# A change to a kernel

A Trainium2 kernel in raw Bass. Each change is traced through the code before it is run; then its result is given, and at the end why.

## The inputs

From the reference program:

~~~python
kernel_name = 'mk_sandwich_d1_jaxref_r8_0aab4e'
~~~

The reference program's inputs, by name, type and shape:

~~~text
L0_attn_input_states: float32 [4, 512, 512]
L0_attn_in_proj_w: float32 [18560, 512]
L0_attn_conv_w: float32 [10240, 1, 4]
L0_attn_conv_b: float32 [10240]
L0_attn_dt_bias: float32 [128]
L0_attn_A_log: float32 [128]
L0_attn_D: float32 [128]
L0_attn_norm_w: float32 [8192]
L0_attn_out_w: float32 [512, 8192]
L0_ffn_gate_w: float32 [8, 512]
L0_ffn_base_w: float32 [512, 512]
L0_ffn_base_b: float32 [512]
L0_ffn_lora_A: float32 [8, 16, 512]
L0_ffn_lora_B: float32 [8, 512, 16]
~~~

## The kernel

This version passes the check below. Parts that the changes do not touch are left out, as marked.

~~~python
from contextlib import ExitStack
import concourse.bass as bass
from concourse import mybir
F32 = mybir.dt.float32
F32R = mybir.dt.float32r
BF16 = mybir.dt.bfloat16
U32 = mybir.dt.uint32
ALU = mybir.AluOpType
ACT = mybir.ActivationFunctionType
P = 128
BATCH, SEQ, HID = 4, 512, 512
TOKENS = BATCH * SEQ
TILES = TOKENS // P
HEADS, HD, NS, GROUPS = 128, 64, 128, 8
HG = HEADS // GROUPS
HH = HG // 2
GW = HG * HD
HW = HH * HD
INTER = HEADS * HD
TAPS = 4
KT = HID // P
UT = 256
CU = UT // P
UNITS = TOKENS // UT
XC = GW // P
CT = XC + 2
GI = CU * 2
ITEMS = CT + GI
STEPS = CU * 2
PAR = CT * (TAPS + 1) + XC
NARR = 5
WPIECES = CT + 2 * KT + XC
EPS = 1e-5
E, TOPK, RANK = 8, 2, 16
ER = E * RANK
SCALING = 32.0 / 16.0
DT, WDL, EC, CUM, DD = range(NARR)
def phase_inputs(nc, a, dr):
    with ExitStack() as ctx:
        def sb(name, shape, dt=F32):
            return ctx.enter_context(nc.sbuf_tensor(name, shape, dt))
        def pb(name):
            return ctx.enter_context(nc.psum_tensor(name, [P, 512], F32))
        def sem(name):
            return ctx.enter_context(nc.semaphore(name))
# ... lines 46 to 61 left out
        W = GROUPS * TILES * HG
# ... lines 63 to 103 left out
        NB = W // 512
# ... lines 105 to 142 left out
            def _(pool):
                pool.memset(zero[:, :], 0.0).then_inc(zeroed, 1)
                pool.memset(ident[:, :], 0.0).then_inc(consts, 1)
                pool.memset(incl[:, :], 1.0).then_inc(consts, 1)
                pool.memset(rest[:, :], 1.0).then_inc(consts, 1)
                pool.wait_ge(consts, 4)
                pool.affine_select(out=ident[:, :], in_=ident[:, :], compare_op=ALU.not_equal, fill=1.0,
                                   base=0, pattern=[[-1, P]], channel_multiplier=1).then_inc(consts, 1)
                pool.affine_select(out=incl[:, :], in_=incl[:, :], compare_op=ALU.is_ge, fill=0.0,
                                   base=0, pattern=[[1, P]], channel_multiplier=-1).then_inc(consts, 1)
                pool.affine_select(out=rest[:, :], in_=rest[:, :], compare_op=ALU.is_gt, fill=0.0,
                                   base=0, pattern=[[-1, P]], channel_multiplier=1).then_inc(consts, 1)
                with pool.Fori(0, TILES // 2) as n:
                    for i in range(2):
                        pool.wait_ge(stat, 4 * n + 2 * i + 2)
                        pool.tensor_tensor(rstd[:, i, :], mv[:, i, 1:2], eps_t[:, :], ALU.add).then_inc(var_eps, 1)
                        pool.wait_ge(var_eps, 2 * n + i + 1)
                        pool.tensor_tensor(rstd[:, i, :], rstd[:, i, :], mhalf[:, :], ALU.pow).then_inc(rstd_done, 1)
# ... lines 161 to 237 left out
            def _(act):
                with act.Fori(0, TILES // 2) as n:
                    for i in range(2):
                        act.wait_ge(turned, 2 * n + i + 1)
                        act.wait_ge(xt_out[i], 16 * n)
                        act.activation(xhl[:, i, 0, :, :].rearrange("p k t -> p (k t)"), pT[i][:, :],
                                       ACT.Copy).then_inc(hi_done, 1)
                act.wait_ge(v, 1)
                act.activation(e[:, :], e[:, :], ACT.Exp, scale=-1.0).then_inc(s, 1)
                act.wait_ge(v, 2)
                act.activation(ln[:, :], u[:, :], ACT.Ln).then_inc(s, 1)
                act.activation(a_b[:, :], alog_b[:, :], ACT.Exp).then_inc(s, 1)
                act.wait_ge(cum_t, NB)
                act.activation(tok[:, :, EC, :], cum[:, :].rearrange("p (n h) -> p n h", h=HG),
                               ACT.Exp).then_inc(s, 1)
                for n in range(NB):
                    act.wait_ge(cum_mm, NB)
                    last = act.activation(u[:, n * 512:(n + 1) * 512], pRn[n], ACT.Exp)
                last.then_inc(s, 1)
# ... lines 257 to 287 left out
def phase_mixer(nc, a, dr):
    with ExitStack() as ctx:
        def sb(name, shape, dt=F32):
            return ctx.enter_context(nc.sbuf_tensor(name, shape, dt))
        def pb(name):
            return ctx.enter_context(nc.psum_tensor(name, [P, 512], F32))
        def sem(name):
            return ctx.enter_context(nc.semaphore(name))
        Wc = sb("Wc", [P, 2, CT, KT, P], F32R)
# ... lines 297 to 301 left out
        xT = sb("xT", [P, 2, 2, KT, UT], F32R)
        hsT = sb("hsT", [P, 2, XC, UT])
        bcT = sb("bcT", [P, 2, 2, UT])
        pre = sb("pre", [P, 2, TAPS - 1 + UT])
        conv = sb("conv", [P, 2, UT])
# ... lines 307 to 312 left out
        S = sb("S", [P, STEPS, HH, P])
# ... lines 314 to 331 left out
        pA = [pb("pA0"), pb("pA1")]
# ... lines 333 to 346 left out
        def step_n(q, s, k):
            return 2 * STEPS * q + STEPS * s + k + 1
        def item_n(q, s, i):
            return 2 * ITEMS * q + ITEMS * s + i + 1
        def conv_n(q, s, j):
            return 2 * CT * q + CT * s + j + 1
        def chunk_n(q, s, c):
            return 2 * CU * q + CU * s + c + 1
        def unit_n(q, s):
            return 2 * q + s + 1
        def earlier(unit, k=0):
            return k > 0 or unit[1] == 1 or not isinstance(unit[0], int) or unit[0] > 0
        def has_inter(s, k):
            return not (s == 0 and k < 2)
        def has_state(s, k):
            return not (s == 1 and k >= 2)
        def inter_n(q, s, k):
            return 6 * q + STEPS * s + k - 1
        def state_n(q, s, k):
            return 6 * q + STEPS * s + k + 1
        def decay_n(q, s, k):
            return 4 * q + STEPS * s + k - 1
        def head_bc(t):
            return t.unsqueeze(2).broadcast_to([P, HH, HD])
        def by_head(t):
            return t.rearrange("p (h d) -> p h d", h=HH)
# ... lines 373 to 375 left out
        def slots(eng, body):
            body(None, (0, 0), 0, 0, False)
            with eng.Fori(0, GROUPS - 1) as g:
                with eng.Fori(0, BATCH - 1) as v:
                    q = g * BATCH + v
                    body((q, 0), (q, 1), g, v, False)
                    body((q, 1), (q + 1, 0), g, v, False)
                q = g * BATCH + BATCH - 1
                body((q, 0), (q, 1), g, BATCH - 1, True)
                body((q, 1), (q + 1, 0), g, BATCH - 1, True)
            g = GROUPS - 1
            with eng.Fori(0, BATCH - 1) as v:
                q = v + g * BATCH
                body((q, 0), (q, 1), g, v, False)
                body((q, 1), (q + 1, 0), g, v, False)
            q = GROUPS * BATCH - 1
            body((q, 0), (q, 1), g, BATCH - 1, False)
            body((q, 1), None, g, BATCH - 1, False)
        def w_n(g, p):
            return WPIECES * g + p + 1
        with nc.Block() as block:
            @block.sync
            def _(sp):
                def weights(g, p, free):
                    if free is not None:
                        sp.wait_ge(w_lo, free)
                    if p < CT:
                        src = a["wc"][bass.ds(g * CT + p, 1), :, :].rearrange("o p n -> (o p) n")
                    elif p < CT + 2 * KT:
                        src = a["wg"][bass.ds(g * 2 * KT + p - CT, 1), :, :].rearrange("o p n -> (o p) n")
                    else:
                        src = a["wo"][bass.ds(g * XC + p - CT - 2 * KT, 1), :, :].rearrange("o p n -> (o p) n")
                    sp.dma_start(raw[:, p % 2, :], src).then_inc(w_in[p % 2], 16)
# ... lines 409 to 412 left out
                def load_tok(g, b, s):
                    sp.dma_start(tok[:, s, :, :, :].rearrange("p c a h -> p (c a h)"),
                                 dr["tok_f"][bass.ds(g * UNITS + 2 * b + s, 1)]
                                 .rearrange("o p n -> (o p) n")).then_inc(tok_in[s], 16)
                def load_cum(g, b, s, k):
                    row = g * TILES * HG + (b * 4 + 2 * s + k // 2) * HG + (k % 2) * HH
                    sp.dma_start(S[:, k, :, :].rearrange("p h i -> p (h i)"),
                                 dr["cum"][bass.ds(row, HH), :].rearrange("h i -> (h i)")
                                 .partition_broadcast(P)).then_inc(cum_in[k], 16)
                def load_acc(w, v, c):
                    q, s = w
                    if earlier(w):
                        sp.wait_ge(acc_out[c], 32 * q + 16 * s)
                    sp.dma_start(acc[:, c, :], dr["acc"][bass.ds(4 * v + 2 * s + c, 1)]
                                 .rearrange("o p n -> (o p) n")).then_inc(acc_in[c], 16)
# ... lines 428 to 432 left out
                def body(w, u, g, v, reload):
# ... lines 434 to 448 left out
                    if u is not None and not final:
                        sp.wait_ge(item, item_n(u[0], u[1], -1))
                        load_xt(v + 1 if has_next else 0, s)
                    if u is not None:
                        if earlier(w):
                            sp.wait_ge(g_ok, step_n(q, s, -1))
                        load_tok(ug, ub, 1 - s)
                    first = 0 if s == 0 else CT
                    if reload:
                        for p in range(first, first + 2):
                            weights(g + 1, p, w_n(g + 1, p - 2))
                    for c in range(CU):
                        load_acc(w, v, c)
                    for k in range(STEPS):
                        if u is not None:
                            sp.wait_ge(intra, step_n(q, s, k))
                            load_cum(ug, ub, 1 - s, k)
                        if reload:
                            for p in [(), (2, 3), (4, 5, 6), (7, 8, 9)][k]:
                                if s == 0 or p < 2 * KT:
                                    weights(g + 1, first + p, w_n(g + 1, first + p - 2))
                        if k == 3:
# ... lines 471 to 479 left out
            def _(pe):
                def project(u, i, g, fresh):
                    q, s = u
                    if i == 0:
                        pe.wait_ge(xt_in[s], 16 * q + 16)
                    if fresh:
                        pe.wait_ge(w_lo, w_n(g, i if i < CT else CT + KT * (1 + min(i - CT, 1)) - 1))
                    if earlier(u, i // 2):
                        pe.wait_ge(taken, item_n(q, s, i - 2))
                    A = pA[i % 2]
                    n = 0
                    for k in range(KT):
                        for wl, xl in ((0, 0), (0, 1), (1, 0)):
                            if i < CT:
                                mm = pe.matmul(A[:, 0:UT], Wc[:, wl, i, k, :], xT[:, s, xl, k, :],
                                               start=(n == 0), stop=(n == 3 * KT - 1))
                            else:
                                half, c = (i - CT) % 2, (i - CT) // 2
                                mm = pe.matmul(A[:, :], xT[:, s, xl, k, c * P:(c + 1) * P],
                                               Wg[:, wl, k, half * HW:(half + 1) * HW],
                                               start=(n == 0), stop=(n == 3 * KT - 1))
                            n += 1
                    mm.then_inc(item, 1)
                def turn_x(w, k):
                    q, s = w
                    if k == 0:
                        pe.wait_ge(silued, conv_n(q, s, 5))
                    if k == 1:
                        pe.wait_ge(silued, conv_n(q, s, CT - 1))
                    if earlier(w, k):
                        pe.wait_ge(x_copied, step_n(q, s, k - 1))
                    for j in range(4):
                        mm = pe.transpose(pX[:, j * P:(j + 1) * P],
                                          hsT[:, s, (k % 2) * 4 + j, (k // 2) * P:(k // 2 + 1) * P], ident[:, :])
                    mm.then_inc(turned, 1)
                def score(w):
                    q, s = w
                    pe.wait_ge(silued, conv_n(q, s, 1))
                    if earlier(w):
                        pe.wait_ge(state_ok, state_n(q, s, -1) if s == 1 else 6 * q)
                    for c in range(CU):
                        part = slice(c * P, (c + 1) * P)
                        pe.matmul(pS[:, c * P:(c + 1) * P], bcT[:, s, 0, part], bcT[:, s, 1, part],
                                  start=True, stop=True)
                    for c in range(CU):
                        part = slice(c * P, (c + 1) * P)
                        mm = pe.transpose(pS[:, (CU + c) * P:(CU + c + 1) * P], bcT[:, s, 0, part], ident[:, :])
                    mm.then_inc(bg, 1)
                def scan(w, k):
                    q, s = w
                    pe.wait_ge(xdt_ok, step_n(q, s, k))
                    pe.wait_ge(s_ok, step_n(q, s, k))
                    if earlier(w, k):
                        pe.wait_ge(y_ok, step_n(q, s, k - 1))
                    for h in range(HH):
                        mm = pe.matmul(pY[:, h * HD:(h + 1) * HD], S[:, k, h, :], xdt[:, h * HD:(h + 1) * HD],
                                       start=True, stop=True)
                    mm.then_inc(intra, 1)
                    if has_inter(s, k):
                        pe.wait_ge(state_ok, state_n(q, s, k - 2))
                        half = (k % 2) * HW
                        pe.matmul(pI[:, :], bcT[:, s, 1, (k // 2) * P:(k // 2 + 1) * P],
                                  state[:, half:half + HW], start=True, stop=True).then_inc(inter, 1)
                    if has_state(s, k):
                        pe.wait_ge(xw_ok, state_n(q, s, k))
                        if k == 0:
                            pe.wait_ge(bgc, unit_n(q, s))
                        else:
                            pe.wait_ge(state_ok, state_n(q, s, k - 1))
                        pe.matmul(pS[:, :], Bt[:, k // 2, :], xw[:, :], start=True, stop=True).then_inc(states, 1)
                def turn_g(w, k):
                    q, s = w
                    pe.wait_ge(g_ok, step_n(q, s, k))
                    if earlier(w, k):
                        pe.wait_ge(g_lo, step_n(q, s, k - 1))
                    for j in range(4):
                        mm = pe.transpose(pG[:, j * P:(j + 1) * P], gg[:, j * P:(j + 1) * P], ident[:, :])
                    mm.then_inc(g_turned, 1)
                def output(w, g, k):
                    q, s = w
                    if s == 0 and k < 2:
                        pe.wait_ge(w_lo, w_n(g, CT + 2 * KT + 4 * k + 3))
                    if k % 2 == 0 and earlier(w, k):
                        pe.wait_ge(acc_ok, chunk_n(q, s, k // 2 - 1))
                    pe.wait_ge(g_lo, step_n(q, s, k))
                    n = 0
                    for j in range(4):
                        for gl, wl in ((0, 0), (0, 1), (1, 0)):
                            mm = pe.matmul(pO[:, :], gT[:, gl, j, :], Wo[:, wl, (k % 2) * 4 + j, :],
                                           start=(k % 2 == 0 and n == 0), stop=(k % 2 == 1 and n == 11))
                            n += 1
                    mm.then_inc(o_mm, 1)
                def body(w, u, g, v, reload):
                    fresh = u is not None and u[1] == 0 and (w is None or reload)
                    ug = g if w is None else g + 1
                    def items(*which):
                        if u is not None:
                            for i in which:
                                project(u, i, ug, fresh)
                    if w is None:
                        items(*range(CT))
                        score(u)
                        items(CT)
                        turn_x(u, 0)
                        items(CT + 1, CT + 2, CT + 3)
                        return
                    scan(w, 0)
                    turn_x(w, 1)
                    items(0, 1, 2)
                    scan(w, 1)
                    turn_x(w, 2)
                    turn_g(w, 0)
                    items(3, 4)
                    output(w, g, 0)
                    scan(w, 2)
                    turn_x(w, 3)
                    turn_g(w, 1)
                    items(5, 6)
                    output(w, g, 1)
                    scan(w, 3)
                    turn_g(w, 2)
                    items(7, 8)
                    output(w, g, 2)
                    items(9)
                    turn_g(w, 3)
                    if u is not None:
                        score(u)
                    items(10)
                    if u is not None:
                        turn_x(u, 0)
                    output(w, g, 3)
                    items(11, 12, 13)
                pe.wait_ge(consts, 4)
                slots(pe, body)
            @block.scalar
            def _(act):
                def split(g, p, used):
                    act.wait_ge(w_in[p % 2], 16 * (WPIECES // 2 * g + p // 2 + 1))
                    if used is not None:
                        act.wait_ge(*used)
                    if p < CT:
                        act.activation(Wc[:, 0, p, :, :].rearrange("p k c -> p (k c)"), raw[:, p % 2, :],
                                       ACT.Copy).then_inc(w_hi, 1)
                    elif p < CT + 2 * KT:
                        half, k = divmod(p - CT, KT)
                        act.activation(Wg[:, 0, k, half * HW:(half + 1) * HW], raw[:, p % 2, :],
                                       ACT.Copy).then_inc(w_hi, 1)
                    else:
                        j = p - CT - 2 * KT
                        act.wait_ge(par_ok, g + 1)
                        act.activation(Wo[:, 0, j, :], raw[:, p % 2, :], ACT.Copy,
                                       scale=par[:, CT * (TAPS + 1) + j:CT * (TAPS + 1) + j + 1]).then_inc(w_hi, 1)
                def take(u, i):
                    q, s = u
                    act.wait_ge(item, item_n(q, s, i))
                    if i >= CT:
                        half, c = (i - CT) % 2, (i - CT) // 2
                        if earlier(u):
                            act.wait_ge(g_ok, step_n(q, s, 2 * c + half) - STEPS)
                        act.activation(sgate[:, c, half * HW:(half + 1) * HW], pA[i % 2][:, :],
                                       ACT.Silu).then_inc(taken, 1)
                        return
                    if earlier(u, i // 2):
                        act.wait_ge(conved, conv_n(q, s, i - 2))
                    act.activation(pre[:, i % 2, TAPS - 1:], pA[i % 2][:, 0:UT], ACT.Copy).then_inc(taken, 1)
                def silu(u, j):
                    q, s = u
                    act.wait_ge(conved, conv_n(q, s, j))
                    out = bcT[:, s, j, :] if j < 2 else hsT[:, s, j - 2, :]
                    act.activation(out, conv[:, j % 2, :], ACT.Silu).then_inc(silued, 1)
                def copy_x(w, k):
                    q, s = w
                    act.wait_ge(turned, step_n(q, s, k))
                    if earlier(w, k):
                        act.wait_ge(xD_ok, step_n(q, s, k - 1))
                    act.activation(xtok[:, :], pX[:, :], ACT.Copy).then_inc(x_copied, 1)
                def relu(w, k):
                    q, s = w
                    if k == 0:
                        act.wait_ge(tok_in[s], 16 * q + 16)
                    act.wait_ge(cum_in[k], 32 * q + 16 * s + 16)
                    if has_inter(s, k) and has_state(s, k):
                        act.activation(cdec[:, k, :], S[:, k, :, P - 1], ACT.Copy).then_inc(cum_last, 1)
                        act.wait_ge(cum_last, decay_n(q, s, k))
                    for h in range(HH):
                        n = (k % 2) * HH + h
                        last = act.activation(S[:, k, h, :], S[:, k, h, :], ACT.Relu, scale=-1.0,
                                              bias=tok[:, s, k // 2, CUM, n:n + 1])
                    last.then_inc(relued, 1)
                def decay(w, k):
                    q, s = w
                    act.wait_ge(relued, step_n(q, s, k))
                    if has_inter(s, k) and has_state(s, k):
                        act.activation(cdec[:, k, :], cdec[:, k, :], ACT.Exp).then_inc(cdec_ok, 1)
                    act.activation(S[:, k, :, :], S[:, k, :, :], ACT.Exp, scale=-1.0).then_inc(exped, 1)
                def square(w, k):
                    q, s = w
                    act.wait_ge(g_ok, step_n(q, s, k))
                    act.activation(sq[:, :], gg[:, :], ACT.Square, scale=GW ** -0.5,
                                   accum_out=ss[:, k:k + 1]).then_inc(squared, 1)
                def hi(w, k):
                    q, s = w
                    act.wait_ge(g_turned, step_n(q, s, k))
                    if earlier(w, k):
                        act.wait_ge(o_mm, step_n(q, s, k - 1))
                    act.activation(gT[:, 0, :, :].rearrange("p j t -> p (j t)"), pG[:, :],
                                   ACT.Copy).then_inc(g_hi, 1)
                def body(w, u, g, v, reload):
                    def proj(*which):
                        if u is not None:
                            for i in which:
                                take(u, i)
                                if 1 <= i <= CT:
                                    silu(u, i - 1)
                    def new_weights(*which):
                        for p in which:
                            if reload and w[1] == 0:
                                split(g + 1, p, (item, item_n(u[0], u[1], p)))
                            elif reload and p < 2 * KT:
                                split(g + 1, CT + p, (item, item_n(w[0], w[1], ITEMS - 1)))
                    if w is None:
                        for p in range(CT):
                            split(0, p, None)
                            if p >= 1:
                                take(u, p - 1)
                            if p >= 2:
                                silu(u, p - 2)
                        take(u, CT - 1)
                        silu(u, CT - 2)
                        silu(u, CT - 1)
                        for p in range(CT, WPIECES):
                            split(0, p, None)
                        for k in range(STEPS):
                            relu(u, k)
                        for k in range(STEPS):
                            decay(u, k)
                        copy_x(u, 0)
                        for i in range(CT, ITEMS):
                            take(u, i)
                        return
                    copy_x(w, 1)
                    proj(0, 1, 2)
                    copy_x(w, 2)
                    new_weights(0)
                    hi(w, 0)
                    square(w, 0)
                    if u is not None:
                        relu(u, 0)
                    proj(3, 4)
                    new_weights(1, 2)
                    copy_x(w, 3)
                    hi(w, 1)
                    square(w, 1)
                    if u is not None:
                        relu(u, 1)
                    proj(5, 6)
                    new_weights(3, 4)
                    hi(w, 2)
                    square(w, 2)
                    if u is not None:
                        relu(u, 2)
                    proj(7, 8)
                    new_weights(5, 6)
                    proj(9)
                    new_weights(7)
                    if u is not None:
                        silu(u, CT - 1)
                        relu(u, 3)
                    hi(w, 3)
                    square(w, 3)
                    if u is not None:
                        for k in range(STEPS):
                            decay(u, k)
                        copy_x(u, 0)
                        take(u, CT)
                    new_weights(8)
                    if u is not None:
                        take(u, CT + 1)
                    new_weights(9)
                    if u is not None:
                        take(u, CT + 2)
                    if reload and w[1] == 1:
                        for p in range(CT + 2 * KT, WPIECES):
                            split(g + 1, p, (o_mm, step_n(w[0], 1, 3)))
                    if u is not None:
                        take(u, CT + 3)
                slots(act, body)
            @block.vector
            def _(dve):
                def split(g, p):
                    dve.wait_ge(w_hi, w_n(g, p))
                    if p < CT:
                        dst = Wc[:, :, p, :, :].rearrange("p l k c -> p l (k c)")
                    elif p < CT + 2 * KT:
                        half, k = divmod(p - CT, KT)
                        dst = Wg[:, :, k, half * HW:(half + 1) * HW]
                    else:
                        j = p - CT - 2 * KT
                        n = CT * (TAPS + 1) + j
                        dve.scalar_tensor_tensor(out=Wo[:, 1, j, :], in0=raw[:, p % 2, :], scalar=par[:, n:n + 1],
                                                 in1=Wo[:, 0, j, :].bitcast(F32), op0=ALU.mult,
                                                 op1=ALU.subtract).then_inc(w_lo, 1)
                        return
                    dve.tensor_sub(dst[:, 1, :], raw[:, p % 2, :], dst[:, 0, :].bitcast(F32)).then_inc(w_lo, 1)
                def convolve(u, j):
                    q, s = u
                    b = j % 2
                    n = conv_n(q, s, j - 1)
                    tp = lambda x: par[:, j * (TAPS + 1) + x:j * (TAPS + 1) + x + 1]
                    dve.wait_ge(taken, item_n(q, s, j))
                    if earlier(u, j // 2):
                        dve.wait_ge(silued, conv_n(q, s, j - 2))
                    dve.tensor_copy(pre[:, b, 0:TAPS - 1],
                                    zero3[:, :] if s == 0 else tails[:, j, :]).then_inc(pre_ok, 1)
                    dve.tensor_scalar(conv[:, b, :], pre[:, b, TAPS - 1:], tp(TAPS - 1), tp(TAPS),
                                      ALU.mult, ALU.add).then_inc(tap, 1)
                    dve.wait_ge(pre_ok, n + 1)
                    for t in range(TAPS - 1):
                        dve.wait_ge(tap, (TAPS - 1) * n + t + 1)
                        ins = dve.scalar_tensor_tensor(out=conv[:, b, :], in0=pre[:, b, t:t + UT], scalar=tp(t),
                                                       in1=conv[:, b, :], op0=ALU.mult, op1=ALU.add)
                        if t < TAPS - 2:
                            ins.then_inc(tap, 1)
                        elif s == 0:
                            dve.tensor_copy(tails[:, j, :], pre[:, b, UT:UT + TAPS - 1]).then_inc(conved, 1)
                        else:
                            ins.then_inc(conved, 1)
                def mask_scores(w):
                    q, s = w
                    dve.wait_ge(bg, unit_n(q, s))
                    dve.tensor_tensor(Gm[:, :, :], pS[:, 0:CU * P].rearrange("p (c i) -> p c i", c=CU),
                                      mask[:, :].unsqueeze(1).broadcast_to([P, CU, P]), ALU.mult)
                    dve.tensor_copy(Bt[:, :, :].rearrange("p c n -> p (c n)"),
                                    pS[:, CU * P:2 * CU * P]).then_inc(bgc, 1)
                def scores(w, k):
                    q, s = w
                    if k == 0:
                        dve.wait_ge(bgc, unit_n(q, s))
                    dve.wait_ge(exped, step_n(q, s, k))
                    dve.tensor_tensor(S[:, k, :, :], S[:, k, :, :],
                                      Gm[:, k // 2, :].unsqueeze(1).broadcast_to([P, HH, P]),
                                      ALU.mult).then_inc(s_ok, 1)
                def sums(w, k):
                    q, s = w
                    if earlier(w, k):
                        dve.wait_ge(g_ok, step_n(q, s, k - 1))
                    dve.wait_ge(xD_ok, step_n(q, s, k))
                    dve.wait_ge(intra, step_n(q, s, k))
                    ins = dve.tensor_tensor(ya[:, :], pY[:, :], xD[:, :], ALU.add)
                    if has_inter(s, k):
                        dve.wait_ge(inter, inter_n(q, s, k))
                        ins = dve.tensor_tensor(by_head(yb[:, :]), by_head(pI[:, :]),
                                                head_bc(tok_of(s, k, EC)), ALU.mult)
                    ins.then_inc(y_ok, 1)
                def update(w, k):
                    q, s = w
                    if not has_state(s, k):
                        return
                    half = slice((k % 2) * HW, (k % 2) * HW + HW)
                    dve.wait_ge(states, state_n(q, s, k))
                    if has_inter(s, k):
                        dve.wait_ge(decayed, decay_n(q, s, k))
                        dve.tensor_tensor(state[:, half], pS[:, :], state[:, half], ALU.add).then_inc(state_ok, 1)
                    else:
                        dve.tensor_copy(state[:, half], pS[:, :]).then_inc(state_ok, 1)
                def lo(w, k):
                    q, s = w
                    dve.wait_ge(g_hi, step_n(q, s, k))
                    dve.tensor_sub(gT[:, 1, :, :].rearrange("p j t -> p (j t)"), pG[:, :],
                                   gT[:, 0, :, :].rearrange("p j t -> p (j t)").bitcast(F32)).then_inc(g_lo, 1)
                def accumulate(w, c):
                    q, s = w
                    dve.wait_ge(o_mm, step_n(q, s, 2 * c + 1))
                    dve.wait_ge(r_ok, chunk_n(q, s, c))
                    dve.wait_ge(acc_in[c], 32 * q + 16 * s + 16)
                    dve.scalar_tensor_tensor(out=acc[:, c, :], in0=pO[:, :], scalar=rv[:, c:c + 1],
                                             in1=acc[:, c, :], op0=ALU.mult, op1=ALU.add).then_inc(acc_ok, 1)
                def body(w, u, g, v, reload):
                    def conv(*which):
                        if u is not None:
                            for j in which:
                                convolve(u, j)
                    def new_weights(*which):
                        for p in which:
                            if reload and w[1] == 0:
                                split(g + 1, p)
                            elif reload and p < 2 * KT:
                                split(g + 1, CT + p)
                    if w is None:
                        for p in range(CT):
                            split(0, p)
                            if p >= 1:
                                convolve(u, p - 1)
                        convolve(u, CT - 1)
                        for p in range(CT, WPIECES):
                            split(0, p)
                        mask_scores(u)
                        for k in range(STEPS):
                            scores(u, k)
                        return
                    if reload and w[1] == 1:
                        dve.tensor_copy(par[:, :], params[:, bass.ds(g + 1, 1), :]
                                        .rearrange("p o n -> p (o n)")).then_inc(par_ok, 1)
                        dve.wait_ge(par_ok, g + 2)
                    sums(w, 0)
                    conv(0, 1)
                    update(w, 0)
                    conv(2)
                    new_weights(0)
                    sums(w, 1)
                    lo(w, 0)
                    conv(3)
                    update(w, 1)
                    conv(4)
                    new_weights(1, 2)
                    sums(w, 2)
                    lo(w, 1)
                    conv(5)
                    update(w, 2)
                    conv(6)
                    new_weights(3, 4)
                    accumulate(w, 0)
                    sums(w, 3)
                    lo(w, 2)
                    conv(7)
                    update(w, 3)
                    conv(8)
                    new_weights(5, 6)
                    conv(9)
                    new_weights(7)
                    if u is not None:
                        mask_scores(u)
                    lo(w, 3)
                    if u is not None:
                        for k in range(STEPS):
                            scores(u, k)
                    new_weights(8, 9)
                    if reload and w[1] == 1:
                        for p in range(CT + 2 * KT, WPIECES):
                            split(g + 1, p)
                    accumulate(w, 1)
                dve.memset(zero3[:, :], 0.0)
                dve.memset(eps_t[:, :], EPS)
                dve.memset(mhalf[:, :], -0.5).then_inc(consts, 1)
                dve.wait_ge(par_in, 16)
# ... lines 925 to 929 left out
            def _(pool):
# ... lines 931 to 950 left out
                def gate(w, k):
# ... lines 952 to 956 left out
                    if earlier(w, k):
                        pool.wait_ge(g_turned, step_n(q, s, k - 1))
                        pool.wait_ge(squared, step_n(q, s, k - 1))
                    pool.wait_ge(taken, item_n(q, s, CT + k))
                    half = (k % 2) * HW
                    pool.tensor_tensor(gg[:, :], ya[:, :], sgate[:, k // 2, half:half + HW],
                                       ALU.mult).then_inc(g_ok, 1)
# ... lines 964 to 1006 left out
def phase_experts(nc, a, dr, out):
    with ExitStack() as ctx:
        def sb(name, shape, dt=F32):
            return ctx.enter_context(nc.sbuf_tensor(name, shape, dt))
        def pb(name):
            return ctx.enter_context(nc.psum_tensor(name, [P, 512], F32))
        def sem(name):
            return ctx.enter_context(nc.semaphore(name))
        NR = E + ER
# ... lines 1016 to 1024 left out
        NB = 4
# ... lines 1026 to 1055 left out
        with nc.Block() as block:
# ... lines 1057 to 1084 left out
            def _(pool):
                pool.memset(ident[:, :], 0.0).then_inc(consts, 1)
                pool.memset(eidx[:, :], 0.0).then_inc(consts, 1)
                pool.wait_ge(consts, 3)
                pool.affine_select(out=ident[:, :], in_=ident[:, :], compare_op=ALU.not_equal, fill=1.0,
                                   base=0, pattern=[[-1, P]], channel_multiplier=1).then_inc(consts, 1)
                pool.iota(eidx[:, :], pattern=[[1, E]], base=0, channel_multiplier=0,
                          allow_small_or_imprecise_dtypes=True).then_inc(consts, 1)
                with pool.Fori(0, TILES // NB) as n:
                    for c in range(2 * 3 * 2):
                        which, i = (c // 2) % 3, c % 2
                        pool.wait_ge(var_ok, 12 * n + c + 1)
                        pool.tensor_tensor(rs[:, i, which:which + 1], mv[:, i, which, 1:2], eps_t[:, :],
                                           ALU.add).then_inc(rsum, 1)
                        pool.wait_ge(rsum, 12 * n + c + 1)
                        pool.tensor_tensor(rs[:, i, which:which + 1], rs[:, i, which:which + 1], mhalf[:, :],
                                           ALU.pow).then_inc(rstd_ok, 1)
            @block.scalar
            def _(act):
                with act.Fori(0, TILES // NB) as n:
                    for p in range(2):
                        for i in range(2):
                            act.wait_ge(turned, 4 * n + 2 * p + i + 1)
                            act.activation(xnT[:, i, :, :].rearrange("p k t -> p (k t)"), pT[i][:, :],
                                           ACT.Copy).then_inc(xT_ok, 1)
                        for i in range(2):
                            act.wait_ge(gap_ok, 4 * n + 2 * p + i + 1)
                            act.activation(ex[:, i, :], gap[:, i, :], ACT.Exp).then_inc(ex_ok, 1)
                        for i in range(2):
                            act.wait_ge(low_turned, 4 * n + 2 * p + i + 1)
                            act.activation(lowT[:, i, :], pL[i][0:ER, 0:P], ACT.Copy).then_inc(lowT_ok, 1)
# ... lines 1116 to 1144 left out
            def _(dve):
# ... lines 1146 to 1149 left out
                PER_BODY = NB * 17
# ... lines 1151 to 1212 left out
def program(nc, a, out):
    dr = {
        "xt": nc.dram_tensor("scratch_xt", [UNITS, P, 2, KT, UT], F32).ap(),
        "tok": nc.dram_tensor("scratch_tok", [GROUPS, UNITS, P, CU, NARR, HG], F32).ap(),
        "cum": nc.dram_tensor("scratch_cum", [GROUPS * TILES * HG, P], F32).ap(),
        "acc": nc.dram_tensor("scratch_acc", [TILES, P, HID], F32).ap(),
# ... lines 1219 to 1223 left out
def kernel(**inputs):
# ... lines 1225 to 1231 left out
    gate, wx, wb, wc = (w[lo:hi].reshape(GROUPS, -1, HID) for lo, hi in (
        (0, INTER), (INTER, 2 * INTER), (2 * INTER, 2 * INTER + GROUPS * NS),
        (2 * INTER + GROUPS * NS, 2 * INTER + 2 * GROUPS * NS)))
# ... lines 1235 to 1260 left out
    aps = {n: nc.dram_tensor("in_" + n, t.shape, _mybir.dt.from_np(t.dtype), kind="ExternalInput").ap()
           for n, t in arrays.items()}
    out = nc.dram_tensor("out", [TOKENS, HID], _mybir.dt.float32, kind="ExternalOutput").ap()
# ... lines 1264 to 1267 left out
~~~

## The check

Each version is built for the chip and then run in the instruction-level simulator with its race detector on. The run must end, and the outputs must be finite and agree with the reference within bounds. A version can fail by a data race, a semaphore race, a deadlock, NaN or inf, wrong values, a read of memory that it has not written, or a refusal by the build. The simulator fills memory that was never written with NaN and refuses most reads of bytes that still belong to an earlier tile.

## Change 1, to the kernel above

~~~diff
--- before.py
+++ after.py
@@ -26,6 +26,10 @@
 CT = XC + 2
 GI = CU * 2
 ITEMS = CT + GI
+ORDER = [("tile", 0), ("tile", 1), ("tile", 2), ("tile", 3), ("tile", 4), ("gate", 0), ("tile", 5), ("tile", 6),
+         ("gate", 1), ("tile", 7), ("tile", 8), ("tile", 9), ("gate", 2), ("gate", 3)]
+AT_TILE = [ORDER.index(("tile", j)) for j in range(CT)]
+AT_GATE = [ORDER.index(("gate", k)) for k in range(GI)]
 STEPS = CU * 2
 PAR = CT * (TAPS + 1) + XC
 NARR = 5
@@ -455,7 +459,7 @@
                         load_tok(ug, ub, 1 - s)
                     first = 0 if s == 0 else CT
                     if reload:
-                        for p in range(first, first + 2):
+                        for p in range(first, first + 3):
                             weights(g + 1, p, w_n(g + 1, p - 2))
                     for c in range(CU):
                         load_acc(w, v, c)
@@ -464,7 +468,7 @@
                             sp.wait_ge(intra, step_n(q, s, k))
                             load_cum(ug, ub, 1 - s, k)
                         if reload:
-                            for p in [(), (2, 3), (4, 5, 6), (7, 8, 9)][k]:
+                            for p in [(3,), (4, 5), (6, 7, 8), (9,)][k]:
                                 if s == 0 or p < 2 * KT:
                                     weights(g + 1, first + p, w_n(g + 1, first + p - 2))
                         if k == 3:
@@ -482,19 +486,20 @@
                     q, s = u
                     if i == 0:
                         pe.wait_ge(xt_in[s], 16 * q + 16)
+                    kind, j = ORDER[i]
                     if fresh:
-                        pe.wait_ge(w_lo, w_n(g, i if i < CT else CT + KT * (1 + min(i - CT, 1)) - 1))
+                        pe.wait_ge(w_lo, w_n(g, j if kind == "tile" else CT + KT * (1 + j % 2) - 1))
                     if earlier(u, i // 2):
                         pe.wait_ge(taken, item_n(q, s, i - 2))
                     A = pA[i % 2]
                     n = 0
                     for k in range(KT):
                         for wl, xl in ((0, 0), (0, 1), (1, 0)):
-                            if i < CT:
-                                mm = pe.matmul(A[:, 0:UT], Wc[:, wl, i, k, :], xT[:, s, xl, k, :],
+                            if kind == "tile":
+                                mm = pe.matmul(A[:, 0:UT], Wc[:, wl, j, k, :], xT[:, s, xl, k, :],
                                                start=(n == 0), stop=(n == 3 * KT - 1))
                             else:
-                                half, c = (i - CT) % 2, (i - CT) // 2
+                                half, c = j % 2, j // 2
                                 mm = pe.matmul(A[:, :], xT[:, s, xl, k, c * P:(c + 1) * P],
                                                Wg[:, wl, k, half * HW:(half + 1) * HW],
                                                start=(n == 0), stop=(n == 3 * KT - 1))
@@ -577,38 +582,35 @@
                             for i in which:
                                 project(u, i, ug, fresh)
                     if w is None:
-                        items(*range(CT))
+                        items(*range(ITEMS))
                         score(u)
-                        items(CT)
                         turn_x(u, 0)
-                        items(CT + 1, CT + 2, CT + 3)
                         return
                     scan(w, 0)
                     turn_x(w, 1)
-                    items(0, 1, 2)
+                    items(0, 1, 2, 3)
                     scan(w, 1)
                     turn_x(w, 2)
                     turn_g(w, 0)
-                    items(3, 4)
+                    items(4, 5)
                     output(w, g, 0)
                     scan(w, 2)
                     turn_x(w, 3)
                     turn_g(w, 1)
-                    items(5, 6)
+                    items(6, 7, 8)
                     output(w, g, 1)
                     scan(w, 3)
                     turn_g(w, 2)
-                    items(7, 8)
+                    items(9, 10)
                     output(w, g, 2)
-                    items(9)
+                    items(11)
                     turn_g(w, 3)
                     if u is not None:
                         score(u)
-                    items(10)
-                    if u is not None:
                         turn_x(u, 0)
+                    items(12)
                     output(w, g, 3)
-                    items(11, 12, 13)
+                    items(13)
                 pe.wait_ge(consts, 4)
                 slots(pe, body)
             @block.scalar
@@ -631,17 +633,18 @@
                                        scale=par[:, CT * (TAPS + 1) + j:CT * (TAPS + 1) + j + 1]).then_inc(w_hi, 1)
                 def take(u, i):
                     q, s = u
+                    kind, j = ORDER[i]
                     act.wait_ge(item, item_n(q, s, i))
-                    if i >= CT:
-                        half, c = (i - CT) % 2, (i - CT) // 2
+                    if kind == "gate":
+                        half, c = j % 2, j // 2
                         if earlier(u):
                             act.wait_ge(g_ok, step_n(q, s, 2 * c + half) - STEPS)
                         act.activation(sgate[:, c, half * HW:(half + 1) * HW], pA[i % 2][:, :],
                                        ACT.Silu).then_inc(taken, 1)
                         return
-                    if earlier(u, i // 2):
-                        act.wait_ge(conved, conv_n(q, s, i - 2))
-                    act.activation(pre[:, i % 2, TAPS - 1:], pA[i % 2][:, 0:UT], ACT.Copy).then_inc(taken, 1)
+                    if earlier(u, j // 2):
+                        act.wait_ge(conved, conv_n(q, s, j - 2))
+                    act.activation(pre[:, j % 2, TAPS - 1:], pA[i % 2][:, 0:UT], ACT.Copy).then_inc(taken, 1)
                 def silu(u, j):
                     q, s = u
                     act.wait_ge(conved, conv_n(q, s, j))
@@ -689,80 +692,75 @@
                         if u is not None:
                             for i in which:
                                 take(u, i)
-                                if 1 <= i <= CT:
-                                    silu(u, i - 1)
+                                kind, j = ORDER[i]
+                                if kind == "tile" and j >= 1:
+                                    silu(u, j - 1)
                     def new_weights(*which):
                         for p in which:
                             if reload and w[1] == 0:
-                                split(g + 1, p, (item, item_n(u[0], u[1], p)))
+                                split(g + 1, p, (item, item_n(u[0], u[1], AT_TILE[p])))
                             elif reload and p < 2 * KT:
                                 split(g + 1, CT + p, (item, item_n(w[0], w[1], ITEMS - 1)))
+                    def weights_out(half):
+                        if reload and w[1] == 1:
+                            for p in range(CT + 2 * KT + 4 * half, CT + 2 * KT + 4 * half + 4):
+                                split(g + 1, p, (o_mm, step_n(w[0], 1, 2 + half)))
                     if w is None:
-                        for p in range(CT):
+                        for p in range(5):
                             split(0, p, None)
-                            if p >= 1:
-                                take(u, p - 1)
-                            if p >= 2:
-                                silu(u, p - 2)
-                        take(u, CT - 1)
-                        silu(u, CT - 2)
+                            proj(*range(p, p + 1))
+                        for p in range(5, WPIECES):
+                            split(0, p, None)
+                        proj(*range(5, ITEMS))
                         silu(u, CT - 1)
-                        for p in range(CT, WPIECES):
-                            split(0, p, None)
                         for k in range(STEPS):
                             relu(u, k)
                         for k in range(STEPS):
                             decay(u, k)
                         copy_x(u, 0)
-                        for i in range(CT, ITEMS):
-                            take(u, i)
                         return
                     copy_x(w, 1)
-                    proj(0, 1, 2)
+                    new_weights(0)
+                    proj(0, 1)
+                    new_weights(1, 2)
+                    proj(2, 3)
+                    new_weights(3)
                     copy_x(w, 2)
-                    new_weights(0)
                     hi(w, 0)
                     square(w, 0)
                     if u is not None:
                         relu(u, 0)
-                    proj(3, 4)
-                    new_weights(1, 2)
+                    proj(4, 5)
+                    new_weights(4)
                     copy_x(w, 3)
                     hi(w, 1)
                     square(w, 1)
                     if u is not None:
                         relu(u, 1)
-                    proj(5, 6)
-                    new_weights(3, 4)
+                    new_weights(5)
+                    proj(6, 7, 8)
+                    new_weights(6, 7)
                     hi(w, 2)
                     square(w, 2)
                     if u is not None:
                         relu(u, 2)
-                    proj(7, 8)
-                    new_weights(5, 6)
-                    proj(9)
-                    new_weights(7)
+                    proj(9, 10, 11)
                     if u is not None:
                         silu(u, CT - 1)
-                        relu(u, 3)
                     hi(w, 3)
                     square(w, 3)
+                    new_weights(8, 9)
                     if u is not None:
-                        for k in range(STEPS):
+                        copy_x(u, 0)
+                        for k in range(STEPS - 1):
                             decay(u, k)
-                        copy_x(u, 0)
-                        take(u, CT)
-                    new_weights(8)
+                        relu(u, STEPS - 1)
+                        decay(u, STEPS - 1)
+                        take(u, 12)
+                    weights_out(0)
                     if u is not None:
-                        take(u, CT + 1)
-                    new_weights(9)
-                    if u is not None:
-                        take(u, CT + 2)
-                    if reload and w[1] == 1:
-                        for p in range(CT + 2 * KT, WPIECES):
-                            split(g + 1, p, (o_mm, step_n(w[0], 1, 3)))
-                    if u is not None:
-                        take(u, CT + 3)
+                        take(u, 13)
+                    weights_out(1)
                 slots(act, body)
             @block.vector
             def _(dve):
@@ -786,7 +784,7 @@
                     b = j % 2
                     n = conv_n(q, s, j - 1)
                     tp = lambda x: par[:, j * (TAPS + 1) + x:j * (TAPS + 1) + x + 1]
-                    dve.wait_ge(taken, item_n(q, s, j))
+                    dve.wait_ge(taken, item_n(q, s, AT_TILE[j]))
                     if earlier(u, j // 2):
                         dve.wait_ge(silued, conv_n(q, s, j - 2))
                     dve.tensor_copy(pre[:, b, 0:TAPS - 1],
@@ -866,13 +864,13 @@
                             elif reload and p < 2 * KT:
                                 split(g + 1, CT + p)
                     if w is None:
-                        for p in range(CT):
+                        for p in range(5):
                             split(0, p)
-                            if p >= 1:
-                                convolve(u, p - 1)
-                        convolve(u, CT - 1)
-                        for p in range(CT, WPIECES):
+                            convolve(u, p)
+                        for p in range(5, WPIECES):
                             split(0, p)
+                        for j in range(5, CT):
+                            convolve(u, j)
                         mask_scores(u)
                         for k in range(STEPS):
                             scores(u, k)
@@ -881,43 +879,44 @@
                         dve.tensor_copy(par[:, :], params[:, bass.ds(g + 1, 1), :]
                                         .rearrange("p o n -> p (o n)")).then_inc(par_ok, 1)
                         dve.wait_ge(par_ok, g + 2)
+                    new_weights(0)
                     sums(w, 0)
-                    conv(0, 1)
+                    conv(0)
                     update(w, 0)
+                    conv(1)
+                    new_weights(1, 2)
                     conv(2)
-                    new_weights(0)
+                    new_weights(3)
                     sums(w, 1)
                     lo(w, 0)
-                    conv(3)
                     update(w, 1)
-                    conv(4)
-                    new_weights(1, 2)
+                    conv(3, 4)
+                    new_weights(4)
                     sums(w, 2)
                     lo(w, 1)
+                    update(w, 2)
+                    new_weights(5)
                     conv(5)
-                    update(w, 2)
+                    accumulate(w, 0)
                     conv(6)
-                    new_weights(3, 4)
-                    accumulate(w, 0)
+                    new_weights(6, 7)
                     sums(w, 3)
                     lo(w, 2)
-                    conv(7)
                     update(w, 3)
-                    conv(8)
-                    new_weights(5, 6)
-                    conv(9)
-                    new_weights(7)
+                    conv(7, 8, 9)
+                    lo(w, 3)
+                    new_weights(8, 9)
                     if u is not None:
                         mask_scores(u)
-                    lo(w, 3)
-                    if u is not None:
                         for k in range(STEPS):
                             scores(u, k)
-                    new_weights(8, 9)
                     if reload and w[1] == 1:
-                        for p in range(CT + 2 * KT, WPIECES):
+                        for p in range(CT + 2 * KT, CT + 2 * KT + 4):
                             split(g + 1, p)
                     accumulate(w, 1)
+                    if reload and w[1] == 1:
+                        for p in range(CT + 2 * KT + 4, WPIECES):
+                            split(g + 1, p)
                 dve.memset(zero3[:, :], 0.0)
                 dve.memset(eps_t[:, :], EPS)
                 dve.memset(mhalf[:, :], -0.5).then_inc(consts, 1)
@@ -957,7 +956,7 @@
                     if earlier(w, k):
                         pool.wait_ge(g_turned, step_n(q, s, k - 1))
                         pool.wait_ge(squared, step_n(q, s, k - 1))
-                    pool.wait_ge(taken, item_n(q, s, CT + k))
+                    pool.wait_ge(taken, item_n(q, s, AT_GATE[k]))
                     half = (k % 2) * HW
                     pool.tensor_tensor(gg[:, :], ya[:, :], sgate[:, k // 2, half:half + HW],
                                        ALU.mult).then_inc(g_ok, 1)
~~~

### Trace

1. The hunks in order.
 - Constants: `ORDER`, `AT_TILE`, `AT_GATE` put the gate items at indices 5, 8, 12 and 13 (AT_TILE = 0,1,2,3,4,6,7,9,10,11).
 - SP: three weight pieces are issued up front instead of two, and the per-step list becomes (3),(4,5),(6,7,8),(9). Touches `raw`, `w_in`, `w_lo`.
 - PE `project`: kind and j come from `ORDER`, which alters the `w_lo` wait. Banks pA0/pA1 still follow i%2.
 - PE `body`: new positions for items, `score` and `turn_x(u, 0)`.
 - Act `take`: `pre` is indexed by j%2, `pA` by i%2, and the `conved` guard uses j.
 - Act `body`: new places for splits, takes, `copy_x(u, 0)`, `relu(u, 3)`; Wo is split in two halves against `o_mm`.
 - DVE: `convolve` waits `taken` at AT_TILE[j]; the body is reordered.
 - Pool `gate`: waits `taken` at AT_GATE[k].

 Sizes: XC=8, CT=10, KT=4, ITEMS=14, WPIECES=26.

2. Is the `pre` indexing safe now that item and tile parity differ? Tile 5 is item 6: it reads `pA[0]` and writes `pre[:, 1]`. `project` waits `item_n(q, s, i - 2)` on `taken` for pA. `take` waits `conv_n(q, s, j - 2)`, which is conv 3, the last user of `pre[:, 1]`. DVE's convolve(5) then waits `item_n(q, s, AT_TILE[j])`, item 6. The buffer and the bank each have their own guard, so this closes.

3. Is `sgate` overwritten too early with gate 0 at item 5? The take waits `step_n(q, s, 2 * c + half) - STEPS`, which is w's step k on `g_ok`. For gate 0 that precedes `proj(4, 5)` anyway, since `square(w, 0)` waits on the same count. Pool's gate for the next unit waits AT_GATE[k]. Closed by the `g_ok` wait in `take`.

4. Does the prologue run? Act splits pieces 0..4 with takes 0..4 between them; silu p-1 waits conv p-1, and DVE does split p then convolve p in the same order. Act then splits 5..25 before `proj(*range(5, ITEMS))`. PE's item 5 needs `w_lo` at piece 13 and item 8 needs piece 17. DVE reaches both after convolve(4), without needing take 5 or later. Act has issued those splits before its first wait on item 5, so the prologue does not jam on the printed lines.

5. Reload slot with w=(q,0), u=(q,1). `fresh` is false, because u[1]==1, so PE does not wait on `w_lo` for items. SP issues pieces 0, 1, 2; piece 2 needs `w_lo` at piece 0. DVE's first action is `new_weights(0)`, and Act's split(0) follows `copy_x(w, 1)` and waits item 0 of u, which PE issues after turn_x(w,1). Pieces 1 and 2 follow take 0 and take 1, and item 2 needs only taken 0. Piece 5 waits item 6, which follows `turn_g(w, 1)`; its inputs are already available. Pieces 6 and 7 come after takes 6..8 on Act; here item 8 needs only taken 6. No cycle appears in this slot.

6. Reload slot with w=(q,1), u=(q+1,0), from `body((q, 1), (q + 1, 0), g, BATCH - 1, True)`. Here `fresh` is true and `ug` is g+1. `new_weights(p)` on Act and DVE means pieces 10+p. Gate 0 (item 5) waits `w_n(g+1, 10 + 4 - 1)`, piece 13, which is `new_weights(3)`. Act issues that split before `copy_x(w, 2)` and long before `proj(4, 5)`; DVE splits it before `sums(w, 1)`. SP loads 10, 11, 12 up front, and 13 after intra step 0 and piece 11. So item 5 can go.

7. Does the same hold for gate 1, item 8, in that slot? PE's wait is `w_n(g, j if kind == "tile" else CT + KT * (1 + j % 2) - 1)`, with j=1: piece 10+8-1 = 17, so `w_lo` must reach 26(g+1)+18. Piece 17 is p=7 of `new_weights`. Act's order is:
 `new_weights(5)`
 `proj(6, 7, 8)`
 `new_weights(6, 7)`
 `proj(6, 7, 8)` includes `take(u, 8)`, which waits `item` at item_n(q+1, 0, 8). PE increments that only on item 8's last matmul. The split of piece 17 on Act lies behind this wait.

8. Could `w_lo` reach the value another way? It is incremented in DVE's `split`, which first executes `dve.wait_ge(w_hi, w_n(g, p))`. In the printed code `w_hi` comes from Act's `split`. Pieces 16 and 17 are split on Act only by this `new_weights(6, 7)` call; `weights_out` handles 18 onward. Before it, `w_hi` and `w_lo` stop at piece 15, count 26(g+1)+16, while PE needs +18. The cycle is: Act's take 8 waits for PE's item 8; PE's item 8 waits for DVE's split 17; DVE's split 17 waits for Act's split 17; Act's split 17 is queued after take 8. The Trainium skill's PSUM page says ScalarE's queue is strict FIFO, so Act cannot pass its own wait.

9. Could the slot be skipped, or `fresh` be false? `slots` runs the True bodies in every trip of `eng.Fori(0, GROUPS - 1)`, seven trips, the first at g=0, q=3. There u=(4,0) and `u[1] == 0 and (w is None or reload)` is true. The old order had gates at items 10 to 13: gate 1 was item 11, taken after `new_weights(7)`, so the old placement had no such cycle. The new order moves gate 1 to item 8 without moving pieces 16 and 17 ahead of its take.

10. Remaining places. `weights_out(0)` waits `o_mm` step 2, the last reader of Wo j=0..3 (k even); half 1 waits step 3. Both match `output`. `relu(u, 3)` after decays 0..2 keeps the counts of `relued`, `exped` and `cum_last` in k order. `copy_x(u, 0)` waits `turned` from PE, whose `score` and `turn_x` now precede item 12, so nothing there needs Act's later takes. Bodies of `gate` and `scale_x` are partly left out and are not needed for the finding.

11. Weighing: the accesses checked are ordered by semaphores, so no race is found on the printed lines. The wait cycle among Act, PE and DVE at item 8 of unit (4,0) does not depend on timing: it is certain on the first weight reload, before any output is complete. The forecast is a deadlock.

Verdict before the run: it deadlocks (chance of passing: 3 in 100).

### Result

The version deadlocked.

~~~text
DeadlockException: Deadlock detected!
simulate(): machine quiescent with 6 timeline(s) still parked — deadlock:
  Core 0: PE waits for DVE, DVE waits for PE.
  The program has branches, so an instruction said to be still to come may never run.
  Core 0: PE is stuck at I-3116 (RegisterAlu, just before kernel.py:503): w_lo (Sem169) is 42 and must be >= 44. DVE I-7447 (TensorTensor, kernel.py:781) adds 1 on each pass of its loop, and DVE is stuck in that loop at I-8049; 25 more instructions would add to it.
  Core 0: DVE is stuck at I-8049 (EventSemaphore, just before kernel.py:853): o_mm (Sem163) is 29 and must be >= 30. PE I-1765 (Matmult, kernel.py:573) adds 1 on each pass of its loop, and PE is stuck in that loop at I-3116; 31 more instructions would add to it.
  Core 0: SP is stuck at I-10905 (FusedRegOps, just before kernel.py:423): intra (Sem152) is 31 and must be >= 32. PE I-1597 (Matmult, kernel.py:540) adds 1 on each pass of its loop, and PE is stuck in that loop at I-3116; 31 more instructions would add to it.
  Core 0: PL is stuck at I-9606 (TensorTensor, kernel.py:954): y_ok (Sem157) is 31 and must be >= 32. DVE I-6777 (TensorTensor, kernel.py:826) adds 1 on each pass of its loop, and DVE is stuck in that loop at I-8049; 31 more instructions would add to it.
  Core 0: ACT is stuck at I-5751 (RegisterAlu, just before kernel.py:642): item (Sem139) is 120 and must be >= 121. PE I-1640 (Matmult, kernel.py:499) adds 1 on each pass of its loop, and PE is stuck in that loop at I-3116; 97 more instructions would add to it.
~~~

## Trying a fix

Steps 7 and 8 found the cycle through Act: ACT lacks `item` 121, item 8 of (4,0), ahead of its split of piece 17. The message's PE-DVE cycle is a second one. PE's item 8 needs `w_lo` 26+17+1 = 44 and sees 42. DVE stands in `accumulate(w, 0)` for `o_mm` 30, step (3,1,1), which `output(w, g, 1)` signals only after `items(6, 7, 8)`; DVE's splits of pieces 16 and 17 lie behind that wait. The moved gate 1 set off both. A repair must put `new_weights(6, 7)` before `take(u, 8)` on Act and before `accumulate(w, 0)` on DVE. Either move alone leaves one cycle; both keep the new item order.

~~~diff
--- before.py
+++ after.py
@@ -739,6 +739,7 @@
                         relu(u, 1)
                     new_weights(5)
-                    proj(6, 7, 8)
+                    proj(6, 7)
                     new_weights(6, 7)
+                    proj(8)
                     hi(w, 2)
                     square(w, 2)
@@ -898,7 +899,7 @@
                     new_weights(5)
                     conv(5)
-                    accumulate(w, 0)
                     conv(6)
                     new_weights(6, 7)
+                    accumulate(w, 0)
                     sums(w, 3)
                     lo(w, 2)
~~~

SP loads pieces 16 and 17 after `scan(w, 2)`, so both splits can now precede item 8. The new risk is the s=0 reload slot: piece 7 waits item 9 before take 8 and before `accumulate(w, 0)`. Item 9 needs only taken 7, and `output(w, g, 2)`, which needs that accumulate, follows it. Semaphore totals stay. Left-out Pool lines and SP's loads of the Wo pieces, not yet reached, remain the doubt. Chance of passing: 85 in 100.

The patched version passed the check.

The run confirms that both wait cycles are gone and no race or wrong value hid behind them; neither edit ran alone, and the patched version was not run on a chip. The patch cures the fault. Its price is a new order: in the s=0 reload slot take 8 and `accumulate(w, 0)` now follow item 9. "Item 9 needs only taken 7" holds for the item's own wait alone: PE first meets the waits of `output(w, g, 1)`, `scan(w, 3)` and `turn_g(w, 2)`, some of them answered on lines that are left out. "A repair must" is too strong for the DVE side: issuing `output(w, g, 1)` before item 8 on PE would break that cycle too and keep the item order, but this was not run.

## Why change 1 failed

The rule: a split that feeds an item must not stand, on its own engine, behind a wait that only this item or later PE work can satisfy. It comes from the code's waits, plus the strict FIFO that the Trainium skill states for ScalarE and VectorE. TensorE reorders only LDWEIGHTS, so a chip would hang too. Before the change PE issued gate 1 after `output(w, g, 1)`, so DVE's accumulate could finish first.

The trace in hindsight. Steps 7 and 8 decided it: the Act cycle they give is real, but the pair the message names was missed.

Step 8 is true of the code, but is not what the stop shows, where it says "DVE's split 17 waits for Act's split 17": DVE is parked earlier, in `accumulate(w, 0)`. Step 11's "wait cycle among Act, PE and DVE" likewise leaves out the separate PE–DVE cycle. The result settles the slot named in step 9, and the patched version, which moves the two splits on both engines, passes.

To carry over. When an item that needs freshly loaded weights is moved earlier on one engine, check on every engine that produces those weights that the producing split is issued before any wait whose answer needs that item or later work of the engine that issues it. Check each such engine separately, since one cycle can hide another.
